# A change to a kernel

A Trainium2 kernel in raw Bass. Each change is traced through the code before it is run; then its result is given, and at the end why.

## The inputs

The reference program's inputs, by name, type and shape:

~~~text
L0_attn_x: float32 [4, 512, 128]
L0_attn_w_qkv: float32 [384, 128]
L0_attn_w_o: float32 [128, 128]
L0_ffn_Wqkv: float32 [6, 128, 3072]
L0_ffn_q_scale: float32 [6, 64]
L0_ffn_k_scale: float32 [6, 64]
L0_ffn_Wo: float32 [6, 1024, 128]
L0_ffn_ln_g: float32 [6, 128]
L0_ffn_ln_b: float32 [6, 128]
L0_ffn_W1: float32 [6, 128, 682]
L0_ffn_b1: float32 [6, 682]
L0_ffn_W2: float32 [6, 341, 128]
L0_ffn_b2: float32 [6, 128]
~~~

## The kernel

This version passes the check below. Parts that the changes do not touch are left out, as marked.

~~~python
from contextlib import ExitStack
import concourse.bass as bass
import numpy as np
from concourse import mybir
F32 = mybir.dt.float32
BF16 = mybir.dt.bfloat16
F32R = mybir.dt.float32r
ALU = mybir.AluOpType
ACT = mybir.ActivationFunctionType
AX_X = mybir.AxisListType.X
P = 128
SEQS, SEQ = 4, 512
TPS = SEQ // P
DEPTH = 6
PASSES = 2
HEADS, DH = 16, 64
INNER = HEADS * DH
HALF = INNER // 2
UH = HEADS // 2
PAIRS = UH // 2
WIN = 32
WPT = P // WIN
KEYS = 2 * WIN
HID = int(P * 4 * 2 / 3)
CHUNKS = [(c, min(P, HID - c)) for c in range(0, HID, P)]
NCH = len(CHUNKS)
UPS = 2 * TPS
UPL = UPS * SEQS
UPP = UPL * DEPTH
QK_SCALE = 8.0
SQUARE_SCALE = 256.0
SQUARE_FLOOR = 1e-24 * SQUARE_SCALE ** 2
EPS = 1e-5
MASKED = -1e30
ONE, DMA_ONE = 1, 16
BLOCKS = 6
HS = SEQ // 2
MEAN_AT, VAR_AT, SPREAD_AT, NORM_AT, GATED_AT, DOWN_AT, ADD_AT = 3, 4, 6, 7, 8, 9, 10
TAIL = UPS + 3
def rotary_base():
    half = np.arange(0, DH, 2, dtype=np.float32)
    inv_freq = (1.0 / np.float32(10000.0) ** (half / np.float32(DH))).astype(np.float32)
    t = np.arange(SEQ, dtype=np.float32)
    freqs = t[:, None] * inv_freq[None, :]
    freqs = np.concatenate([freqs, freqs], -1)
    base = (half + 0.4 * DH) / (1.4 * DH)
    power = (t - SEQ // 2) / (WIN // 2)
    scale = base[None, :].astype(np.float64) ** power[:, None]
    scale = np.concatenate([scale, scale], -1)
    cos, sin = np.cos(freqs.astype(np.float64)), np.sin(freqs.astype(np.float64))
    sign = np.where(np.arange(DH) < DH // 2, 1.0, -1.0)
    out = np.empty((2, 2, SEQ, DH))
    for qk, s in enumerate((scale, 1.0 / scale)):
        out[0, qk] = cos * s
        out[1, qk] = sin * s * sign
    out = out.reshape(2, 2, TPS, P, DH).transpose(3, 2, 0, 1, 4)
    return np.ascontiguousarray(0.5 * SQUARE_SCALE * out).astype(np.float32)
def score_mask():
    ws, hp, q, first, g, key = np.meshgrid(
        np.arange(2), np.arange(2), np.arange(WIN), np.arange(2), np.arange(2), np.arange(KEYS), indexing="ij")
    prev = key < WIN
    seen = np.where(prev, key >= q, key - WIN <= q)
    seen &= ~((first == 0) & (g == 0) & (ws == 0) & prev)
    return np.where(seen, 0.0, MASKED).reshape(P, 2, 2 * KEYS)
def build(nc, x, w_qkv, w_o, Wqkv, Wo, W1, W2, scales_dram, vecs_dram, rot_dram, mask_dram, ident_dram, out):
    ctx = ExitStack()
    with ctx:
        def sb(name, shape, dt=F32):
            return ctx.enter_context(nc.sbuf_tensor(name, shape, dt))
        def sem(name):
            return ctx.enter_context(nc.semaphore(name))
# ... lines 72 to 93 left out
        xs_lo = [sb(f"xs_lo{i}", [P, SEQ], F32R) for i in range(2)]
        sq = sb("sq", [P, 2 * UH, DH])
        rotated = sb("rotated", [P, 4, 2, UH, DH])
        rot_c = [rotated[:, h, :, :, :] for h in range(2)]
        rot_s = [rotated[:, 2 + h, :, :, :] for h in range(2)]
        xtok = rotated[:, 0:2, :, :, :].rearrange("p i a h d -> p (i a h d)").rearrange("p (n d) -> p n d", d=P)
        mac_fd = [rotated[:, s, 0, :, :].rearrange("p h d -> p (h d)") for s in range(SEQS)]
        mac_sq = [rotated[:, s, 1, :, :].rearrange("p h d -> p (h d)") for s in range(SEQS)]
        ss = [sb(f"ss{h}", [P, 2 * UH]) for h in range(2)]
        ss_floor = sb("ss_floor", [P, 2 * UH, 2])
        ss_log = sb("ss_log", [P, 2 * UH])
        guess = [sb(f"guess{h}", [P, 2 * UH]) for h in range(2)]
        three = sb("three", [P, 2 * UH])
        residue = sb("residue", [P, 2 * UH])
        rn = sb("rn", [P, 2 * UH])
        qt = [sb(f"qt{h}", [P, PAIRS, P]) for h in range(2)]
        kt = [sb(f"kt{h}", [P, PAIRS, WIN + SEQ]) for h in range(2)]
        vn = [sb(f"vn{h}", [P, UH, DH]) for h in range(2)]
        vs = [sb(f"vs{h}", [P, UH, DH]) for h in range(2)]
        vtail = [sb(f"vtail{h}", [P, UH, DH]) for h in range(2)]
        prob = [sb(f"prob{h}", [P, PAIRS * 2, KEYS]) for h in range(2)]
        row_max = [sb(f"row_max{h}", [P, PAIRS * 2]) for h in range(2)]
        den = sb("den", [P, PAIRS * 2])
        rden = [sb(f"rden{h}", [P, PAIRS * 2]) for h in range(2)]
# ... lines 118 to 133 left out
        woT = sb("woT", [P, P])
        hsum = sb("hsum", [P, SEQS])
        vsum = sb("vsum", [P, SEQS])
        tr0, tr1 = (ctx.enter_context(nc.psum_tensor(n, [P, 512], F32)) for n in ("tr0", "tr1"))
        s_ps, of_ps, qk_ps = (ctx.enter_context(nc.psum_tensor(n, [P, 2, 512], F32)) for n in ("s_ps", "of_ps", "qk_ps"))
        score_rows = s_ps[:, :, 0:PAIRS * KEYS].rearrange("p a (r k) -> p a r k", k=KEYS)
        o_ps = of_ps[:, :, 0:HS]
        f_ps = of_ps[:, :, HS:SEQ]
        wide = [tr0[:, :], tr1[:, :], s_ps[:, 0, :], s_ps[:, 1, :]]
        gated_up = [f_ps[:, 0, :], tr0[:, 0:HS], tr1[:, 0:HS]]
        gated_gate = [f_ps[:, 1, :], tr0[:, HS:SEQ], tr1[:, HS:SEQ]]
        consts_in = sem("consts_in")
        consts_ready = sem("consts_ready")
        zeros_ready = sem("zeros_ready")
        vecs_in = sem("vecs_in")
        x_in = sem("x_in")
        mid_w_in = sem("mid_w_in")
        block_in = [sem(f"block_in{i}") for i in range(2)]
        wo_in = sem("wo_in")
        w1_in = sem("w1_in")
# ... lines 154 to 160 left out
        xs_in = sem("xs_in")
        xs_hi_ready = sem("xs_hi_ready")
        xs_split = sem("xs_split")
        qk_ready = sem("qk_ready")
        v_ready = sem("v_ready")
        sq_ready = sem("sq_ready")
        summed = sem("summed")
        logs_ready = sem("logs_ready")
        guess_ready = sem("guess_ready")
        newton_step = sem("newton_step")
        ss_ready = sem("ss_ready")
        rot_parts = sem("rot_parts")
        rot_added = sem("rot_added")
        rn_ready = sem("rn_ready")
        qkn_ready = sem("qkn_ready")
        qtp_ready = sem("qtp_ready")
        ktp_ready = sem("ktp_ready")
        qt_ready = sem("qt_ready")
        kt_ready = sem("kt_ready")
# ... lines 180 to 185 left out
        pt_ready = sem("pt_ready")
# ... lines 187 to 210 left out
        hid_ready = sem("hid_ready")
# ... lines 212 to 230 left out
        def slots(p):
            return range(p * UPP - 2, (p + 1) * UPP + TAIL)
        def live(p, u):
            return p * UPP <= u < (p + 1) * UPP
        def ffn_of(p, n, at):
            it = (n - at) // UPS - 1
            return it if (n - at) % UPS == 0 and p * SEQS * DEPTH <= it < (p + 1) * SEQS * DEPTH else None
        def staged_for(p, n, at):
            it = n // UPS + 1
            return it if live(p, n) and n % UPS == at and it < (p + 1) * SEQS * DEPTH else None
        def layer_slot(p, n):
            return (n // UPL, n % UPL) if live(p, n) else (0, -1)
        def layers_done(p, it):
            return max(0, it - SEQS * (p * DEPTH) - SEQS + 1) + p * SEQS * DEPTH
        block = ctx.enter_context(nc.Block())
        @block.sync
        def _(sp):
            for released in (*vs_in, *vtail_in):
                sp.sem_inc(released, DMA_ONE)
            sp.dma_start(xtok[:, :, :], x.rearrange("(n p) d -> p n d", p=P)).then_inc(x_in, 16)
            sp.dma_start(ident[:, :], ident_dram).then_inc(consts_in, 16)
            def load_block(g, b):
                k = g * BLOCKS + b
                if k >= 2:
                    sp.wait_ge(wqkv_split, k - 1)
                sp.dma_start(staging[k % 2][:, :], Wqkv[g % DEPTH, :, b * HALF:(b + 1) * HALF]).then_inc(block_in[k % 2], 16)
            def load_wo(g):
                sp.wait_ge(y_ready, ONE + UPL * max(0, g - 1))
                sp.dma_start(wo[g % 2][:, :, :, :].rearrange("p h a n -> p (h a n)"), Wo[g % DEPTH, :, :]).then_inc(wo_in, 16)
            def load_w1(g):
                sp.wait_ge(w1_split, ONE + g)
                sp.dma_start(w1[:, :], W1[g % DEPTH, :, :]).then_inc(w1_in, 16)
            def load_w2(g):
                sp.wait_ge(fy_ready, ONE + SEQS * g)
                for j, (c, n) in enumerate(CHUNKS):
                    sp.dma_start(w2[0:n, j, :], W2[g % DEPTH, c:c + n, :]).then_inc(w2_in, 16)
            def stage_tokens(p, it):
                if it % (SEQS * DEPTH) < SEQS:
                    sp.wait_ge(mac_ready, SEQS * 2 * p + it % SEQS + 1)
                else:
                    sp.wait_ge(xa_ready, ONE + it - SEQS + 1)
                sp.wait_ge(xs_split, ONE + it)
                s = it % SEQS
                sp.dma_start(xs[0:DH, :], xa[0:DH, s, :]).then_inc(xs_in, 16)
                sp.dma_start(xs[DH:P, 1:SEQ], xa[DH:P, s, 0:SEQ - 1]).then_inc(xs_in, 16)
            def shift_ffn(it):
                sp.wait_ge(y_added, ONE + UPS * (it + 1))
                sp.wait_ge(fcen_ready, ONE + it)
                s = it % SEQS
                sp.dma_start(fs[0:DH, :], xa[0:DH, s, :]).then_inc(fs_in, 16)
                sp.dma_start(fs[DH:P, 1:SEQ], xa[DH:P, s, 0:SEQ - 1]).then_inc(fs_in, 16)
            def shift_values(U):
                TG, h = U // 2, U % 2
                sp.wait_ge(o_ready, ONE + max(0, U - 1))
                sp.wait_ge(vtail_in[h], TG * 16 + DMA_ONE)
                sp.dma_start(vs[h][0:WIN, :, :], vtail[h][0:WIN, :, :]).then_inc(vhead_in[h], 16)
                sp.wait_ge(vn_ready, ONE + U + 1)
                sp.dma_start(vs[h][WIN:P, :, :], vn[h][0:P - WIN, :, :]).then_inc(vs_in[h], 16)
                sp.wait_ge(vhead_in[h], TG * 16 + 16)
                sp.dma_start(vtail[h][0:WIN, :, :], vn[h][P - WIN:P, :, :]).then_inc(vtail_in[h], 16)
# ... lines 291 to 293 left out
            sp.dma_start(mask[:, :, :], mask_dram).then_inc(consts_in, 16)
            sp.dma_start(scales[:, :, :, :], scales_dram.unsqueeze(0).to_broadcast([P, DEPTH, 2, DH])).then_inc(vecs_in, 16)
            sp.dma_start(vecs[:, :, :], vecs_dram).then_inc(vecs_in, 16)
            sp.dma_start(wqkv_rows[:, :], w_qkv[2 * P:3 * P, :]).then_inc(mid_w_in, 16)
# ... lines 298 to 303 left out
            for p in range(PASSES):
                stage_tokens(p, p * SEQS * DEPTH)
                for n in slots(p):
                    if live(p, n):
                        shift_values(n)
                    if (it := staged_for(p, n, 0)) is not None:
                        stage_tokens(p, it)
                    if (it := ffn_of(p, n, MEAN_AT - 1)) is not None:
                        shift_ffn(it)
                    g, m = layer_slot(p, n)
                    if g + 1 < PASSES * DEPTH:
                        if m >= 0 and m % 4 == 0 and m // 4 < BLOCKS:
                            load_block(g + 1, m // 4)
                        if m == 5:
                            load_wo(g + 1)
                        if m == 13:
                            load_w1(g + 1)
                    if m == 12 and g > 0:
                        load_w2(g)
            sp.wait_ge(tokens_ready, SEQS)
            sp.dma_start(out.rearrange("(n p) d -> p n d", p=P), xtok[:, :, :]).then_inc(out_done, 16)
            sp.wait_ge(out_done, 16)
        @block.gpsimd
        def _(pool):
            for released in (rn_ready, rot_added, qkn_ready, probn_ready, w1_split, frstd_ready):
                pool.sem_inc(released, ONE)
            for h in range(2):
                nc.gpsimd.memset(vtail[h][:, :, :], 0.0).then_inc(zeros_ready, 1)
                nc.gpsimd.memset(kt[h][:, :, :], 0.0).then_inc(zeros_ready, 1)
            nc.gpsimd.memset(three[:, :], 3.0)
            nc.gpsimd.memset(ss_floor[:, :, :], SQUARE_FLOOR)
            nc.gpsimd.memset(mean_mat[:, :], 1.0 / P).then_inc(zeros_ready, 1)
            nc.gpsimd.memset(minus_half[:, :], -0.5).then_inc(zeros_ready, 1)
            nc.gpsimd.memset(xs[:, 0:1], 0.0).then_inc(zeros_ready, 1)
            nc.gpsimd.memset(fs[:, 0:1], 0.0).then_inc(zeros_ready, 1)
            pool.wait_ge(zeros_ready, 8)
            def split_low(g, b):
                k = g * BLOCKS + b
                pool.wait_ge(wqkv_hi_ready, k + 1)
                cols = slice(b * HALF, (b + 1) * HALF)
                nc.gpsimd.tensor_tensor(wqkv_lo[g % 2][:, cols], staging[k % 2][:, :], wqkv_hi[g % 2][:, cols], ALU.subtract
                                        ).then_inc(wqkv_split, 1)
            def split_w1(g):
                pool.wait_ge(w1_hi_ready, g + 1)
                nc.gpsimd.tensor_tensor(w1_lo[:, :], w1[:, :], w1_hi[:, :], ALU.subtract).then_inc(w1_split, 1)
            def rotary_tables(g, t):
                pool.wait_ge(rot_parts, ONE + UPL * max(0, g - 1))
                pool.wait_ge(vecs_in, 32)
                pool.wait_ge(consts_in, 48)
                nc.gpsimd.tensor_tensor(rot[g % 2][:, t, :, :, :].rearrange("p c a d -> p c (a d)"),
                                        rot_base[:, t, :, :, :].rearrange("p c a d -> p c (a d)"),
                                        scales[:, g % DEPTH, :, :].rearrange("p a d -> p (a d)").unsqueeze(1).to_broadcast([P, 2, 2 * DH]),
                                        ALU.mult).then_inc(rot_ready, 1)
            def add_rotated(U):
                pool.wait_ge(rot_parts, ONE + U + 1)
                h = U % 2
                nc.gpsimd.tensor_tensor(rot_c[h], rot_c[h], rot_s[h], ALU.add).then_inc(rot_added, 1)
            def scale_probs(U):
                h = U % 2
                pool.wait_ge(rden_ready, ONE + U + 1)
                nc.gpsimd.tensor_tensor(prob[h][:, :, :], prob[h][:, :, :],
                                        rden[h][:, :].unsqueeze(2).to_broadcast([P, 2 * PAIRS, KEYS]), ALU.mult
                                        ).then_inc(probn_ready, 1)
            def inverse_norms(U):
                h = U % 2
                pool.wait_ge(guess_ready, ONE + U + 1)
                nc.gpsimd.tensor_tensor(residue[:, :], guess[h][:, :], guess[h][:, :], ALU.mult).then_inc(newton_step, 1)
                pool.wait_ge(newton_step, 3 * U + 1)
                nc.gpsimd.tensor_tensor(residue[:, :], residue[:, :], ss[h][:, :], ALU.mult).then_inc(newton_step, 1)
                pool.wait_ge(newton_step, 3 * U + 2)
                nc.gpsimd.tensor_tensor(residue[:, :], three[:, :], residue[:, :], ALU.subtract).then_inc(newton_step, 1)
                pool.wait_ge(newton_step, 3 * U + 3)
                pool.wait_ge(qkn_ready, ONE + U)
                nc.gpsimd.tensor_tensor(rn[:, :], guess[h][:, :], residue[:, :], ALU.mult).then_inc(rn_ready, 1)
            def normalise(U):
                h = U % 2
                pool.wait_ge(rn_ready, ONE + U + 1)
                pool.wait_ge(rot_added, ONE + U + 1)
                folded = rot_c[h].rearrange("p a h d -> p (a h) d")
                nc.gpsimd.tensor_tensor(folded, folded, rn[:, :].unsqueeze(2).to_broadcast([P, 2 * UH, DH]), ALU.mult
                                        ).then_inc(qkn_ready, 1)
            def macaron_std(n):
                s = n % SEQS
                pool.wait_ge(mvar_ready, n + 1)
                nc.gpsimd.tensor_tensor(mac_rstd[:, s, :], mac_var[:, s, :], minus_half[:, 0:TPS], ALU.pow).then_inc(mrstd_ready, 1)
            for t in range(TPS):
                rotary_tables(0, t)
            for b in range(BLOCKS):
                split_low(0, b)
            for p in range(PASSES):
                for s in range(SEQS):
                    macaron_std(2 * p * SEQS + s)
                for n in slots(p):
                    if live(p, n - 1):
                        scale_probs(n - 1)
                    if live(p, n + 1):
                        inverse_norms(n + 1)
                        normalise(n + 1)
                    if (it := ffn_of(p, n, VAR_AT + 1)) is not None:
                        pool.wait_ge(fvar_ready, ONE + it + 1)
                        nc.gpsimd.tensor_tensor(rstd[:, :], var[:, :], minus_half[:, 0:TPS], ALU.pow).then_inc(frstd_ready, 1)
                    g, m = layer_slot(p, n)
                    if m == 11:
                        split_w1(g)
                    if g + 1 < PASSES * DEPTH:
                        if m >= 0 and m % 4 == 3 and m // 4 < BLOCKS:
                            split_low(g + 1, m // 4)
                        if m in (13, 17, 21, 25):
                            rotary_tables(g + 1, (m - 13) // 4)
                    if live(p, n + 2):
                        add_rotated(n + 2)
                if p == 0:
                    for s in range(SEQS):
                        macaron_std(SEQS + s)
        @block.scalar
        def _(act):
            for released in (sq_ready, qt_ready, kt_ready, prob_ready, pt_ready, vn_ready, ot_ready, fd_ready, fsq_ready,
                             fn_hi_ready, gate_ready, guess_ready, mask_ready):
                act.sem_inc(released, ONE)
            act.wait_ge(consts_in, 48)
# ... lines 424 to 427 left out
            def macaron_squares(n):
                s = n % SEQS
                act.wait_ge(mcen_ready, n + 1)
                nc.scalar.activation(mac_sq[s], wide[s][:, :], ACT.Square).then_inc(msq_ready, 1)
                nc.scalar.activation(mac_fd[s], wide[s][:, :], ACT.Copy).then_inc(mfd_ready, 1)
            def split_high(g, b):
                k = g * BLOCKS + b
                act.wait_ge(block_in[k % 2], 16 * (k // 2 + 1))
                act.wait_ge(v_ready, ONE + UPL * max(0, g - 1))
                nc.scalar.activation(wqkv_hi[g % 2][:, b * HALF:(b + 1) * HALF], staging[k % 2][:, :], ACT.Copy
                                     ).then_inc(wqkv_hi_ready, 1)
            def split_w1_high(g):
                act.wait_ge(w1_in, 16 * g + 16)
                act.wait_ge(gated_ps, ONE + 2 * NCH * SEQS * g)
                nc.scalar.activation(w1_hi[:, :], w1[:, :], ACT.Copy).then_inc(w1_hi_ready, 1)
            def tokens_high(it):
                act.wait_ge(xs_in, 32 * it + 32)
                act.wait_ge(v_ready, ONE + UPS * max(0, it - 1))
                nc.scalar.activation(xs_hi[it % 2][:, :], xs[:, :], ACT.Copy).then_inc(xs_hi_ready, 1)
            def squares(U):
                act.wait_ge(qk_ready, ONE + U + 1)
                act.wait_ge(summed, ONE + U)
                nc.scalar.activation(sq[:, :, :].rearrange("p a d -> p (a d)"), qk_ps[:, :, :].rearrange("p a n -> p (a n)"),
                                     ACT.Square, scale=SQUARE_SCALE).then_inc(sq_ready, 1)
            def first_guess(U):
                h = U % 2
                act.wait_ge(ss_ready, ONE + U + 1)
                nc.scalar.activation(ss_log[:, :], ss[h][:, :], ACT.Ln).then_inc(logs_ready, 1)
                act.wait_ge(logs_ready, U + 1)
                act.wait_ge(rn_ready, ONE + max(0, U - 1))
                nc.scalar.activation(guess[h][:, :], ss_log[:, :], ACT.Exp, scale=-0.5).then_inc(guess_ready, 1)
            def queries(U):
                act.wait_ge(qtp_ready, ONE + U + 1)
                act.wait_ge(s_ready, ONE + max(0, U - 1))
                nc.scalar.activation(qt[U % 2][:, :, :].rearrange("p a n -> p (a n)"), tr0[:, :], ACT.Copy).then_inc(qt_ready, 1)
            def keys(U):
                act.wait_ge(ktp_ready, ONE + U + 1)
                at = WIN + U // 2 % TPS * P
                nc.scalar.activation(kt[U % 2][:, :, at:at + P], tr1[:, :].rearrange("p (a n) -> p a n", a=PAIRS),
                                     ACT.Copy).then_inc(kt_ready, 1)
            def place_mask(U):
                act.wait_ge(dif_ready, ONE + U)
                nc.scalar.activation(s_ps[:, :, 0:PAIRS * KEYS].rearrange("p a (r k) -> p a r k", k=2 * KEYS),
                                     mask[:, min(U // 2 % TPS, 1), :].unsqueeze(1).unsqueeze(1).to_broadcast([P, 2, 2, 2 * KEYS]),
                                     ACT.Copy).then_inc(mask_ready, 1)
            def exps(U):
                act.wait_ge(dif_ready, ONE + U + 1)
                nc.scalar.activation(prob[U % 2][:, :, :], prob[U % 2][:, :, :], ACT.Exp, scale=QK_SCALE).then_inc(prob_ready, 1)
            def values(U):
                TG, h = U // 2, U % 2
                act.wait_ge(v_ready, ONE + U + 1)
                act.wait_ge(vs_in[h], TG * 16 + DMA_ONE)
                act.wait_ge(vtail_in[h], TG * 16 + DMA_ONE)
                act.wait_ge(o_ready, ONE + max(0, U - 1))
                nc.scalar.activation(vn[h][:, :, :], tr0[:, :].rearrange("p (h d) -> p h d", d=DH), ACT.Copy).then_inc(vn_ready, 1)
            def weights_out(U):
                act.wait_ge(ptp_ready, ONE + U + 1)
                act.wait_ge(o_ready, ONE + max(0, U - 1))
                nc.scalar.activation(pt[U % 2][:, :, :].rearrange("p a n -> p (a n)"), tr1[:, :], ACT.Copy).then_inc(pt_ready, 1)
            def outputs(U):
                act.wait_ge(o_ready, ONE + U + 1)
                act.wait_ge(y_ready, ONE + max(0, U - 1))
                nc.scalar.activation(ot[U % 2][:, :, :, :].rearrange("p g a q -> p g (a q)"), o_ps,
                                     ACT.Copy).then_inc(ot_ready, 1)
            def centred(it):
                act.wait_ge(fcen_ready, ONE + it + 1)
                nc.scalar.activation(fsq[:, :].rearrange("p (a n) -> p a n", a=2), f_ps, ACT.Square).then_inc(fsq_ready, 1)
                nc.scalar.activation(fd[:, :].rearrange("p (a n) -> p a n", a=2), f_ps, ACT.Copy).then_inc(fd_ready, 1)
            def normed_high(it):
                l = it // SEQS % DEPTH
                act.wait_ge(fn_ready, ONE + it + 1)
                act.wait_ge(gated_ps, ONE + 2 * NCH * it)
                nc.scalar.activation(fn_hi[:, :], fd[:, :], ACT.Identity, bias=vecs[:, l, 1:2]).then_inc(fn_hi_ready, 1)
            def gates(it):
                l = it // SEQS % DEPTH
                for i in range(2 * NCH):
                    j, (_, m) = i // 2, CHUNKS[i // 2]
                    k = 2 * NCH * it + i
                    act.wait_ge(gated_ps, ONE + k + 1)
                    act.wait_ge(hid_ready, ONE + max(0, k - 2))
                    nc.scalar.activation(gate[i % 3][0:m, :], gated_gate[i % 3][0:m, :], ACT.Gelu,
                                         bias=vecs[0:m, l, 3 + NCH + j:4 + NCH + j]).then_inc(gate_ready, 1)
            for b in range(BLOCKS):
                split_high(0, b)
            act.wait_ge(vecs_in, 32)
            nc.scalar.preload_act_table_set("natural_log_exp_and_others")
            for p in range(PASSES):
                for s in range(SEQS):
                    macaron_squares(2 * p * SEQS + s)
                act.wait_ge(zeros_ready, 8)
                tokens_high(p * SEQS * DEPTH)
                for n in slots(p):
                    after_gated = ffn_of(p, n - 1, GATED_AT) is not None
                    if live(p, n) and after_gated:
                        queries(n)
                        keys(n)
                    if live(p, n - 1):
                        exps(n - 1)
                    if live(p, n) and n > p * UPP:
                        place_mask(n)
                    if live(p, n + 2):
                        squares(n + 2)
                    if live(p, n) and not after_gated:
                        queries(n)
                        keys(n)
                    if live(p, n + 1):
                        first_guess(n + 1)
                    if live(p, n - 2):
                        outputs(n - 2)
                    if live(p, n):
                        values(n)
                    g, m = layer_slot(p, n)
                    if g + 1 < PASSES * DEPTH and m >= 0 and m % 4 == 2 and m // 4 < BLOCKS:
                        split_high(g + 1, m // 4)
                    if m == 10:
                        split_w1_high(g)
                    if (it := staged_for(p, n, 1)) is not None:
                        tokens_high(it)
                    if (it := ffn_of(p, n, MEAN_AT + 1)) is not None:
                        centred(it)
                    if (it := ffn_of(p, n, NORM_AT)) is not None:
                        normed_high(it)
                    if live(p, n - 1):
# ... lines 551 to 555 left out
                if p == 0:
# ... lines 557 to 559 left out
                    nc.scalar.activation(wvT[:, :], tr0[:, 0:P], ACT.Copy)
                    nc.scalar.activation(woT[:, :], tr0[:, P:2 * P], ACT.Copy).then_inc(tw_out, 1)
                    act.wait_ge(vsum_ps, 1)
                    nc.scalar.activation(vsum[:, :], tr1[:, 0:SEQS], ACT.Copy).then_inc(vsum_ready, 1)
            for s in range(SEQS):
                act.wait_ge(tx_ready, SEQS + s + 1)
# ... lines 566 to 568 left out
        def _(dve):
# ... lines 570 to 573 left out
            dve.wait_ge(zeros_ready, 8)
            nc.vector.tensor_tensor(centre_mat[:, :], ident[:, :], mean_mat[:, :], ALU.subtract).then_inc(consts_ready, 1)
            dve.wait_ge(vecs_in, 32)
            def macaron_variance(n):
                s = n % SEQS
                dve.wait_ge(mvarp_ready, n + 1)
                nc.vector.tensor_scalar(mac_var[:, s, :], wide[s][:, 0:TPS], EPS, None, ALU.add).then_inc(mvar_ready, 1)
            def macaron_out(n):
                s = n % SEQS
                dve.wait_ge(mrb_ready, n + 1)
                nc.vector.tensor_tensor(xa[:, s, :], mac_fd[s], wide[s][:, :], ALU.mult).then_inc(mac_ready, 1)
            def macaron_ln(n0):
                for s in range(SEQS):
                    macaron_variance(n0 + s)
                for s in range(SEQS):
                    macaron_out(n0 + s)
            def tokens_low(it):
                dve.wait_ge(xs_hi_ready, it + 1)
                nc.vector.tensor_tensor(xs_lo[it % 2][:, :], xs[:, :], xs_hi[it % 2][:, :].bitcast(F32), ALU.subtract
                                        ).then_inc(xs_split, 1)
            def rotate(U):
                h, t, g = U % 2, U // 2 % TPS, U // UPL
                dve.wait_ge(sq_ready, ONE + U + 1)
                dve.wait_ge(ktp_ready, ONE + max(0, U - 1))
                if U % UPL == 0:
                    dve.wait_ge(rot_ready, TPS * (g + 1))
                src = qk_ps[:, :, :].rearrange("p a (h d) -> p a h d", d=DH)
                def part(sin, lo, n):
                    return rot[g % 2][:, t, sin, :, lo:lo + n].unsqueeze(2).to_broadcast([P, 2, UH, n])
                nc.vector.tensor_tensor(rot_c[h], src, part(0, 0, DH), ALU.mult)
                H2 = DH // 2
                dve.wait_ge(rot_added, ONE + max(0, U - 1))
                for lo in (0, H2):
                    to = H2 - lo
                    last = nc.vector.tensor_tensor(rot_s[h][:, :, :, to:to + H2], src[:, :, :, lo:lo + H2], part(1, lo, H2), ALU.mult)
                last.then_inc(rot_parts, 1)
            def square_sums(U):
                h = U % 2
                dve.wait_ge(sq_ready, ONE + U + 1)
                dve.wait_ge(ss_ready, ONE + U)
                nc.vector.tensor_reduce(ss_floor[:, :, 0], sq[:, :, :], AX_X, ALU.add).then_inc(summed, 1)
                dve.wait_ge(summed, ONE + U + 1)
                dve.wait_ge(rn_ready, ONE + max(0, U - 1))
                nc.vector.tensor_reduce(ss[h][:, :], ss_floor[:, :, :], AX_X, ALU.max).then_inc(ss_ready, 1)
            def row_maxima(U):
                dve.wait_ge(s_ready, ONE + U + 1)
                nc.vector.tensor_reduce(row_max[U % 2][:, :].rearrange("p (a r) -> p a r", a=2), score_rows, AX_X, ALU.max
                                        ).then_inc(max_ready, 1)
            def differences(U):
                dve.wait_ge(max_ready, ONE + U + 1)
                dve.wait_ge(ptp_ready, ONE + max(0, U - 1))
                top = row_max[U % 2][:, :].rearrange("p (a r) -> p a r", a=2)
                nc.vector.tensor_tensor(prob[U % 2][:, :, :].rearrange("p (a r) k -> p a r k", a=2), score_rows,
                                        top.unsqueeze(3).to_broadcast([P, 2, PAIRS, KEYS]), ALU.subtract).then_inc(dif_ready, 1)
            def prob_sums(U):
                h = U % 2
                dve.wait_ge(prob_ready, ONE + U + 1)
                dve.wait_ge(rden_ready, ONE + U)
                nc.vector.tensor_reduce(den[:, :], prob[h][:, :, :], AX_X, ALU.add).then_inc(den_ready, 1)
                dve.wait_ge(den_ready, U + 1)
                dve.wait_ge(probn_ready, ONE + max(0, U - 1))
                nc.vector.reciprocal(rden[h][:, :], den[:, :]).then_inc(rden_ready, 1)
            def add_output(U):
                dve.wait_ge(y_ready, ONE + U + 1)
                dve.wait_ge(y_added, ONE + U)
                s, t = U // UPS % SEQS, U // 2 % TPS
                cols = xa[:, s, t * P:(t + 1) * P]
                nc.vector.tensor_tensor(cols, tr0[:, 0:P], cols, ALU.add).then_inc(y_added, 1)
            def variance(it):
                dve.wait_ge(fvarp_ready, ONE + it + 1)
                nc.vector.tensor_scalar(var[:, :], f_ps[:, 0, 0:TPS], EPS, None, ALU.add).then_inc(fvar_ready, 1)
            def spread(it):
                l = it // SEQS % DEPTH
                dve.wait_ge(frb_ready, ONE + it + 1)
                halves = fd[:, :].rearrange("p (a n) -> p a n", a=2)
                nc.vector.scalar_tensor_tensor(halves, halves, vecs[:, l, 0:1], f_ps, ALU.mult, ALU.mult).then_inc(fn_ready, 1)
            def normed_low(it):
                l = it // SEQS % DEPTH
                dve.wait_ge(fn_hi_ready, ONE + it + 1)
                nc.vector.scalar_tensor_tensor(fn_lo[:, :], fd[:, :], vecs[:, l, 1:2], fn_hi[:, :].bitcast(F32), ALU.add, ALU.subtract
                                               ).then_inc(fn_split, 1)
            def hidden(it):
                l = it // SEQS % DEPTH
                for i in range(2 * NCH):
                    j, (_, m) = i // 2, CHUNKS[i // 2]
                    half = slice((i % 2) * HS, (i % 2 + 1) * HS)
                    dve.wait_ge(gate_ready, ONE + 2 * NCH * it + i + 1)
                    nc.vector.scalar_tensor_tensor(hid[j][0:m, half], gated_up[i % 3][0:m, :], vecs[0:m, l, 3 + j:4 + j],
                                                   gate[i % 3][0:m, :], ALU.add, ALU.mult).then_inc(hid_ready, 1)
            def add_ffn(it):
                l, s = it // SEQS % DEPTH, it % SEQS
                dve.wait_ge(fy_ready, ONE + it + 1)
                halves = xa[:, s, :].rearrange("p (a n) -> p a n", a=2)
                nc.vector.scalar_tensor_tensor(halves, f_ps, vecs[:, l, 2:3], halves, ALU.add, ALU.add).then_inc(xa_ready, 1)
            for p in range(PASSES):
                if p == 0:
# ... lines 670 to 672 left out
                for n in slots(p):
                    if live(p, n - 1):
                        prob_sums(n - 1)
                    if (it := staged_for(p, n, 2)) is not None:
                        tokens_low(it)
                    if (it := ffn_of(p, n, VAR_AT + 1)) is not None:
                        variance(it)
                    if (it := ffn_of(p, n, SPREAD_AT + 1)) is not None:
                        spread(it)
                    if (it := ffn_of(p, n, NORM_AT + 1)) is not None:
                        normed_low(it)
                    if (it := ffn_of(p, n, ADD_AT)) is not None:
                        add_ffn(it)
                    if live(p, n + 2):
                        rotate(n + 2)
                    if live(p, n):
                        row_maxima(n)
                        differences(n)
                    if live(p, n - 2):
                        add_output(n - 2)
                    if (it := ffn_of(p, n, GATED_AT)) is not None:
                        hidden(it)
                    if live(p, n + 2):
                        square_sums(n + 2)
                dve.wait_ge(xa_ready, ONE + SEQS * DEPTH * (p + 1))
                for s in range(SEQS):
                    nc.vector.scalar_tensor_tensor(x0[:, s, :], xa[:, s, :], 0.5, x0[:, s, :], ALU.mult, ALU.add
                                                   ).then_inc(x0_ready, 1)
                if p == 0:
                    macaron_ln(SEQS)
                    dve.wait_ge(mac_ready, 2 * SEQS)
                    nc.vector.tensor_reduce(hsum[:, :], xa[:, :, :], AX_X, ALU.add).then_inc(hsum_ready, 1)
                    dve.wait_ge(ymid_ps, 1)
                    dve.wait_ge(x0_ready, 2 * SEQS)
                    nc.vector.tensor_tensor(x0[:, :, :], x0[:, :, :], f_ps[:, 0, 0:SEQS].unsqueeze(2).to_broadcast([P, SEQS, SEQ]), ALU.add
                                            ).then_inc(x0_ready, SEQS)
                    dve.wait_ge(x0_ready, 3 * SEQS)
        @block.tensor
        def _(pe):
# ... lines 712 to 737 left out
            def project(dst, U, part):
                it, h, g, t = U // UPS, U % 2, U // UPL, U // 2 % TPS
                tok = slice(t * P, (t + 1) * P)
                hi, lo = xs_hi[it % 2][:, tok], xs_lo[it % 2][:, tok]
                cols = slice(part * INNER + h * HALF, part * INNER + (h + 1) * HALF)
                nc.tensor.matmul(dst, hi, wqkv_hi[g % 2][:, cols], start=True, stop=False)
                nc.tensor.matmul(dst, hi, wqkv_lo[g % 2][:, cols], start=False, stop=False)
                return nc.tensor.matmul(dst, lo, wqkv_hi[g % 2][:, cols], start=False, stop=True)
            def project_qk(U):
                pe.wait_ge(rot_parts, ONE + U)
                if U % UPS == 0:
                    pe.wait_ge(xs_split, ONE + U // UPS + 1)
                if U % UPL == 0:
                    pe.wait_ge(wqkv_split, BLOCKS * (U // UPL + 1))
                project(qk_ps[:, 0, :], U, 0)
                project(qk_ps[:, 1, :], U, 1).then_inc(qk_ready, 1)
            def project_v(U):
                pe.wait_ge(qt_ready, ONE + U + 1)
                project(tr0[:, :], U, 2).then_inc(v_ready, 1)
            def query_heads(p, U):
                h = U % 2
                pe.wait_ge(qkn_ready, ONE + U + 1)
                if live(p, U - 3):
                    pe.wait_ge(y_added, ONE + U - 2)
                else:
                    pe.wait_ge(vn_ready, ONE + U)
                if (it := ffn_of(p, U - 1, GATED_AT)) is not None:
                    pe.wait_ge(hid_ready, ONE + 2 * NCH * it + 5)
                for a in range(PAIRS):
                    last = nc.tensor.transpose(tr0[:, a * P:(a + 1) * P],
                                               rot_c[h][:, 0, 2 * a:2 * a + 2, :].rearrange("p h d -> p (h d)"), ident[:, :])
                last.then_inc(qtp_ready, 1)
            def key_heads(p, U):
                h = U % 2
                if live(p, U - 2):
                    pe.wait_ge(pt_ready, ONE + U - 1)
                else:
                    pe.wait_ge(kt_ready, ONE + U)
                if (it := ffn_of(p, U - 1, GATED_AT)) is not None:
                    pe.wait_ge(hid_ready, ONE + 2 * NCH * (it + 1))
                for a in range(PAIRS):
                    last = nc.tensor.transpose(tr1[:, a * P:(a + 1) * P],
                                               rot_c[h][:, 1, 2 * a:2 * a + 2, :].rearrange("p h d -> p (h d)"), ident[:, :])
                last.then_inc(ktp_ready, 1)
            def scores(U):
# ... lines 783 to 788 left out
                else:
                    pe.wait_ge(mask_ready, ONE + U - U // UPP)
                pe.wait_ge(kt_ready, ONE + U + 1)
                for a1 in range(2):
# ... lines 793 to 804 left out
            def prob_major(p, U):
                pe.wait_ge(probn_ready, ONE + U + 1)
                if live(p, U + 1):
                    pe.wait_ge(kt_ready, ONE + U + 2)
                else:
                    pe.wait_ge(pt_ready, ONE + U)
                for a in range(PAIRS):
                    last = nc.tensor.transpose(tr1[:, a * P:(a + 1) * P],
                                               prob[U % 2][:, 2 * a:2 * a + 2, :].rearrange("p g k -> p (g k)"), ident[:, :])
                last.then_inc(ptp_ready, 1)
            def weigh_values(p, U):
# ... lines 816 to 820 left out
                if (it := ffn_of(p, n, GATED_AT + 1)) is not None:
                    pe.wait_ge(hid_ready, ONE + 2 * NCH * (it + 1))
                if (it := ffn_of(p, n, ADD_AT)) is not None:
                    pe.wait_ge(xa_ready, ONE + it + 1)
                pe.wait_ge(pt_ready, ONE + U + 1)
                pe.wait_ge(vs_in[h], TG * 16 + 16 + DMA_ONE)
                pe.wait_ge(vhead_in[h], TG * 16 + 16)
# ... lines 828 to 851 left out
            def centre(it):
                pe.wait_ge(fs_in, 32 * it + 32)
                pe.wait_ge(xa_ready, ONE + it)
                for i in range(2):
                    last = nc.tensor.matmul(f_ps[:, i, :], centre_mat[:, :], fs[:, i * HS:(i + 1) * HS], start=True, stop=True)
                last.then_inc(fcen_ready, 1)
            def variances(it):
                pe.wait_ge(fd_ready, ONE + it + 1)
                for c in range(TPS):
                    last = nc.tensor.matmul(f_ps[:, 0, c:c + 1], fsq[:, c * P:(c + 1) * P], mean_mat[:, 0:1], start=True, stop=True)
                last.then_inc(fvarp_ready, 1)
            def spread(it):
                pe.wait_ge(frstd_ready, ONE + it + 1)
                for c in range(TPS):
                    last = nc.tensor.matmul(f_ps[:, c // 2, c % 2 * P:(c % 2 + 1) * P], rstd[:, c:c + 1].to_broadcast([P, P]), ident[:, :],
                                            start=True, stop=True)
                last.then_inc(frb_ready, 1)
            def gated(p, n, it):
                pe.wait_ge(fn_split, ONE + it + 1)
                pe.wait_ge(w1_split, ONE + it // SEQS + 1)
                for i in range(2 * NCH):
                    c, m = CHUNKS[i // 2]
                    half = slice((i % 2) * HS, (i % 2 + 1) * HS)
                    if i == 1:
                        pe.wait_ge(y_added, ONE + min(n - 1, (p + 1) * UPP))
                    if i == 2:
                        pe.wait_ge(pt_ready, ONE + min(n, (p + 1) * UPP))
                    if i >= 3:
                        pe.wait_ge(hid_ready, ONE + 2 * NCH * it + i - 2)
                    for part in range(2):
                        dst = (gated_gate if part else gated_up)[i % 3][0:m, :]
                        cols = slice(part * HID + c, part * HID + c + m)
                        nc.tensor.matmul(dst, w1_hi[:, cols], fn_hi[:, half], start=True, stop=False)
                        nc.tensor.matmul(dst, w1_hi[:, cols], fn_lo[:, half], start=False, stop=False)
                        last = nc.tensor.matmul(dst, w1_lo[:, cols], fn_hi[:, half], start=False, stop=True)
                    last.then_inc(gated_ps, 1)
            def down(p, n, it):
                pe.wait_ge(ot_ready, ONE + min(n - 1, (p + 1) * UPP))
                pe.wait_ge(w2_in, 16 * NCH * (it // SEQS + 1))
                pe.wait_ge(hid_ready, ONE + 2 * NCH * (it + 1))
                for j, (c, m) in enumerate(CHUNKS):
                    for i in range(2):
                        last = nc.tensor.matmul(f_ps[:, i, :], w2[0:m, j, :], hid[j][0:m, i * HS:(i + 1) * HS],
                                                start=j == 0, stop=j == NCH - 1)
                last.then_inc(fy_ready, 1)
            for p in range(PASSES):
                macaron_ln(2 * p * SEQS)
                pe.wait_ge(mac_ready, 2 * p * SEQS + SEQS)
                for n in slots(p):
                    after_gated = (it := ffn_of(p, n - 1, GATED_AT)) is not None
                    if after_gated and not live(p, n):
                        pe.wait_ge(hid_ready, ONE + 2 * NCH * (it + 1))
                    if live(p, n + 2):
                        project_qk(n + 2)
# ... lines 906 to 927 left out
                if p == 0:
# ... lines 929 to 931 left out
                    nc.tensor.transpose(tr0[:, 0:P], wqkv_rows[:, :], ident[:, :])
                    nc.tensor.transpose(tr0[:, P:2 * P], wo_rows[:, :], ident[:, :]).then_inc(tw_ready, 1)
                    pe.wait_ge(tw_out, 1)
                    pe.wait_ge(hsum_ready, 1)
                    nc.tensor.matmul(tr1[:, 0:SEQS], wvT[:, :], hsum[:, :], start=True, stop=True).then_inc(vsum_ps, 1)
                    pe.wait_ge(vsum_ready, 1)
                    nc.tensor.matmul(f_ps[:, 0, 0:SEQS], woT[:, :], vsum[:, :], start=True, stop=True).then_inc(ymid_ps, 1)
            for s in range(SEQS):
                pe.wait_ge(x0_ready, 3 * SEQS + s + 1)
# ... lines 941 to 943 left out
def layer_vectors(ln_g, ln_b, b1, b2):
    out = np.zeros((P, DEPTH, 3 + 2 * NCH), np.float32)
    for i, v in enumerate((ln_g, ln_b, b2)):
        out[:, :, i] = v.T
    for part in range(2):
        for j, (c, n) in enumerate(CHUNKS):
            out[0:n, :, 3 + part * NCH + j] = b1[:, part * HID + c:part * HID + c + n].T
    return out
def wo_rows_by_pair(w):
    return w.reshape(DEPTH, HEADS // 2, P, P).transpose(0, 2, 1, 3).reshape(DEPTH, P, -1)
def kernel(**inputs):
# ... lines 955 to 975 left out
    args = [nc.dram_tensor(name, a.shape, mybir.dt.from_np(a.dtype), kind="ExternalInput").ap()
            for name, a in arrays.items()]
    out = nc.dram_tensor("out", (SEQS * SEQ, P), F32, kind="ExternalOutput").ap()
# ... lines 979 to 982 left out
~~~

## The check

Each version is built for the chip and then run in the instruction-level simulator with its race detector on. The run must end, and the outputs must be finite and agree with the reference within bounds. A version can fail by a data race, a semaphore race, a deadlock, NaN or inf, wrong values, a read of memory that it has not written, or a refusal by the build. The simulator fills memory that was never written with NaN and refuses most reads of bytes that still belong to an earlier tile.

## Change 1, to the kernel above

~~~diff
--- before.py
+++ after.py
@@ -103,7 +103,7 @@
         ss_floor = sb("ss_floor", [P, 2 * UH, 2])
         ss_log = sb("ss_log", [P, 2 * UH])
         guess = [sb(f"guess{h}", [P, 2 * UH]) for h in range(2)]
-        three = sb("three", [P, 2 * UH])
+        guess_sq = [sb(f"guess_sq{h}", [P, 2 * UH]) for h in range(2)]
         residue = sb("residue", [P, 2 * UH])
         rn = sb("rn", [P, 2 * UH])
         qt = [sb(f"qt{h}", [P, PAIRS, P]) for h in range(2)]
@@ -167,6 +167,7 @@
         summed = sem("summed")
         logs_ready = sem("logs_ready")
         guess_ready = sem("guess_ready")
+        guess_squared = sem("guess_squared")
         newton_step = sem("newton_step")
         ss_ready = sem("ss_ready")
         rot_parts = sem("rot_parts")
@@ -330,7 +331,6 @@
             for h in range(2):
                 nc.gpsimd.memset(vtail[h][:, :, :], 0.0).then_inc(zeros_ready, 1)
                 nc.gpsimd.memset(kt[h][:, :, :], 0.0).then_inc(zeros_ready, 1)
-            nc.gpsimd.memset(three[:, :], 3.0)
             nc.gpsimd.memset(ss_floor[:, :, :], SQUARE_FLOOR)
             nc.gpsimd.memset(mean_mat[:, :], 1.0 / P).then_inc(zeros_ready, 1)
             nc.gpsimd.memset(minus_half[:, :], -0.5).then_inc(zeros_ready, 1)
@@ -366,15 +366,11 @@
                                         ).then_inc(probn_ready, 1)
             def inverse_norms(U):
                 h = U % 2
-                pool.wait_ge(guess_ready, ONE + U + 1)
-                nc.gpsimd.tensor_tensor(residue[:, :], guess[h][:, :], guess[h][:, :], ALU.mult).then_inc(newton_step, 1)
-                pool.wait_ge(newton_step, 3 * U + 1)
-                nc.gpsimd.tensor_tensor(residue[:, :], residue[:, :], ss[h][:, :], ALU.mult).then_inc(newton_step, 1)
-                pool.wait_ge(newton_step, 3 * U + 2)
-                nc.gpsimd.tensor_tensor(residue[:, :], three[:, :], residue[:, :], ALU.subtract).then_inc(newton_step, 1)
-                pool.wait_ge(newton_step, 3 * U + 3)
+                pool.wait_ge(guess_squared, U + 1)
+                nc.gpsimd.tensor_tensor(residue[:, :], guess_sq[h][:, :], ss[h][:, :], ALU.mult).then_inc(newton_step, 1)
+                pool.wait_ge(newton_step, U + 1)
                 pool.wait_ge(qkn_ready, ONE + U)
-                nc.gpsimd.tensor_tensor(rn[:, :], guess[h][:, :], residue[:, :], ALU.mult).then_inc(rn_ready, 1)
+                nc.gpsimd.scalar_tensor_tensor(rn[:, :], residue[:, :], 3.0, guess[h][:, :], ALU.subtract, ALU.mult).then_inc(rn_ready, 1)
             def normalise(U):
                 h = U % 2
                 pool.wait_ge(rn_ready, ONE + U + 1)
@@ -456,6 +452,8 @@
                 act.wait_ge(logs_ready, U + 1)
                 act.wait_ge(rn_ready, ONE + max(0, U - 1))
                 nc.scalar.activation(guess[h][:, :], ss_log[:, :], ACT.Exp, scale=-0.5).then_inc(guess_ready, 1)
+                act.wait_ge(guess_ready, ONE + U + 1)
+                nc.scalar.activation(guess_sq[h][:, :], guess[h][:, :], ACT.Square).then_inc(guess_squared, 1)
             def queries(U):
                 act.wait_ge(qtp_ready, ONE + U + 1)
                 act.wait_ge(s_ready, ONE + max(0, U - 1))
~~~

### Trace

1. Hunks in order.
- Buffers: `three` (`[P, 16]` fp32, 64 bytes per partition) goes; `guess_sq[0]` and `guess_sq[1]` of that shape come.
- Semaphores: `guess_squared` is added and starts at 0.
- Pool setup: `nc.gpsimd.memset(three[:, :], 3.0)` goes; it carried no increment.
- `inverse_norms`: the wait on `guess_ready` becomes `guess_squared >= U + 1`. The squaring and the `three` subtraction leave Pool, along with two `newton_step` waits. `newton_step` now rises by 1 per U, and the last instruction becomes a `scalar_tensor_tensor` with immediate 3.0, `ALU.subtract`, `ALU.mult`.
- `first_guess`: ScalarE gains a wait on `guess_ready` and a `Square` into `guess_sq[h]`.

2. Setup counts. Does removing the memset disturb `zeros_ready >= 8`? Increments are 2 for `vtail`, 2 for `kt`, then `mean_mat`, `minus_half`, `xs` and `fs`: 8. The removed line counted for nothing there. No printed line reads `three` any more. Net growth is 64 bytes per partition, too small to matter to a total that cannot be formed here.

3. Semaphore arithmetic on ScalarE. `guess_ready` is in ScalarE's released list, so it starts at 1. At U=0 the `Exp` brings it to 2, and the new wait asks for `ONE + 0 + 1` = 2. At U=100 it asks 102, which is what the `Exp` of U=100 gives. At the last U, 2*UPP-1 = 383 (UPS 8, UPL 32, UPP 192), it asks 385, met by the last `Exp`. Only this engine's preceding instruction can reach the value, so the wait is neither early nor endless. It orders the `Square` read of `guess[h]` after the `Exp` write by completion.

4. `guess_squared` starts at 0 and is absent from the released list. U=0 gives 1, and Pool asks `U + 1` = 1; U=383 asks 384 and gets it. Each U is passed once: `live(p, n + 1)` gates both `first_guess(n + 1)` and `inverse_norms(n + 1)`, pass 0 covering 0..191 and pass 1 192..383. No offset differs between passes.

5. What did the removed `guess_ready` wait on Pool protect? It ordered reads of `guess[h]` and, through `logs_ready` and `ss_ready`, of `ss[h]`. The new chain is `ss_ready` to `Ln`, `logs_ready` to `Exp`, `guess_ready` to `Square`, `guess_squared` to Pool. Each link is a wait on the producer's own increment. So `pool.wait_ge(guess_squared, U + 1)` covers `guess_sq[h]`, `guess[h]` and `ss[h]` alike.

6. Overwrites two units later. Can ScalarE overwrite `guess_sq[h]` while Pool still reads the older value? Before the `Exp` of U stands `act.wait_ge(rn_ready, ONE + max(0, U - 1))`. `rn_ready` starts at 1 and the rn of unit k brings it to k+2. At U=2 the wait is for 2, so rn of unit 0 has completed. Pool issued that rn only after `newton_step >= 1`, meaning the read of `guess_sq[0]` had completed. The `Square` of U=2 follows that wait on ScalarE. `guess[h]` is covered by the same line. `ss[h]` is rewritten by VectorE after its own wait at the same value, so it also follows both Pool instructions.

7. `residue` and `rn` are single buffers. `newton_step` counts 1 per U and Pool asks `U + 1`: 1 at U=0, 384 at U=383. This closes the read of `residue` in the new rn. For the next overwrite, `normalise(U)` waits `rn_ready >= ONE + U + 1`, reached only when rn of U completed, and `inverse_norms(U + 1)` follows on the same queue. `rn` itself is rewritten after `qkn_ready >= ONE + U`, kept in place, which means the previous normalise has completed. The Trainium skill's GPSIMD page warns that consecutive Pool instructions are no barrier between cores; here every dependence has a semaphore and stays on the same partitions.

8. Does the extra ScalarE instruction deadlock? It waits only for the `Exp` directly ahead. Pool waits for ScalarE's unit n+1, whose `first_guess` needs `rn_ready` only up to unit n-1, finished on Pool a slot earlier. No cycle is added.

9. Values. The old line was guess * (three - residue). The new one is `(residue - 3.0) * guess`, by the operand order that the kernel's VectorE calls of the same form show. That is the exact negative of the old rn. Does this give wrong values? `folded = rot_c[h].rearrange("p a h d -> p (a h) d")` has 16 rows, `a=0` queries and `a=1` keys, and one `rn` scales both. `query_heads` transposes `a=0`, `key_heads` `a=1`, so both `qt` and `kt` carry a minus sign. The score is a product of the two, and (-1)(-1) restores it, including keys of the previous window, negated in their own unit. The zeros first placed in `kt` are unaffected. `place_mask` is additive on the score and does not depend on the sign. Body lines of `scores` are left out; a query-key product is what the buffers and mask show. Values `vn` never meet `rn`.

10. Square on ScalarE. The kernel already interleaves `ACT.Square` in `squares` with Ln and Exp. The value stays finite: `ss` is floored at `SQUARE_FLOOR`, about 6.6e-20, so guess is at most about 4e9 and its square about 1.5e19, inside fp32. The product with `ss` is near 1.

11. Legality of `nc.gpsimd.scalar_tensor_tensor`. Operands are SBUF, fp32, `[P, 16]`, and the scalar is an immediate. Pool's ban on PSUM is not touched. The Trainium skill does not say whether this form is refused on Pool; the printed kernel uses it only on VectorE. This stays an open risk of a refusal, with no line showing one.

12. Weighing. The riskiest new access is Pool's read of `guess[h]` without its former direct wait, closed by `act.wait_ge(guess_ready, ONE + U + 1)` ahead of the `Square` that raises `guess_squared`. The sign flip cancels in the scores. The remaining doubt is the Pool form of the instruction. The forecast is a pass.

Verdict before the run: it passes the check (chance of passing: 73 in 100).

### Result

The version was refused by the build.

~~~text
ValueError: I-3437: Engine Pool is invalid for TensorScalarPtr instruction. Must be DVE. A scalar_tensor_tensor runs only on the Vector engine (DVE), and the compiler refuses the program. Use nc.vector.scalar_tensor_tensor
  line 977, in kernel: build(nc, *args, out)
  line 327, in build: @block.gpsimd
  line 396, in _: inverse_norms(n + 1)
  line 373, in inverse_norms: nc.gpsimd.scalar_tensor_tensor(rn[:, :], residue[:, :], 3.0, guess[h][:, :], ALU.subtract, ALU.mult).then_inc(rn_ready, 1)
~~~

## Trying a fix

The message rejects the instruction behind `scalar_tensor_tensor`, TensorScalarPtr, on engine Pool, and says it must be on DVE. Line 373 of the trace is the new last instruction of `inverse_norms`, reached from `inverse_norms(n + 1)` at line 396. Step 11 of the trace left exactly this form as an open risk. The change brought it in when it fused the subtraction of 3.0 with the product by `guess[h]`. No other printed `nc.gpsimd` call has the form. The repair must form the same factor with instructions Pool already uses here: a `tensor_tensor` subtraction from a buffer of threes, then a `tensor_tensor` product, with a counted wait between them. Moving the fused form to VectorE would need a new cross-engine handoff; this repair stays in Pool's queue and keeps the squaring on ScalarE.

~~~diff
--- before.py
+++ after.py
@@ -105,4 +105,5 @@
         guess = [sb(f"guess{h}", [P, 2 * UH]) for h in range(2)]
         guess_sq = [sb(f"guess_sq{h}", [P, 2 * UH]) for h in range(2)]
+        three = sb("three", [P, 2 * UH])
         residue = sb("residue", [P, 2 * UH])
         rn = sb("rn", [P, 2 * UH])
@@ -332,4 +333,5 @@
                 nc.gpsimd.memset(vtail[h][:, :, :], 0.0).then_inc(zeros_ready, 1)
                 nc.gpsimd.memset(kt[h][:, :, :], 0.0).then_inc(zeros_ready, 1)
+            nc.gpsimd.memset(three[:, :], 3.0)
             nc.gpsimd.memset(ss_floor[:, :, :], SQUARE_FLOOR)
             nc.gpsimd.memset(mean_mat[:, :], 1.0 / P).then_inc(zeros_ready, 1)
@@ -369,7 +371,9 @@
                 pool.wait_ge(guess_squared, U + 1)
                 nc.gpsimd.tensor_tensor(residue[:, :], guess_sq[h][:, :], ss[h][:, :], ALU.mult).then_inc(newton_step, 1)
-                pool.wait_ge(newton_step, U + 1)
+                pool.wait_ge(newton_step, 2 * U + 1)
+                nc.gpsimd.tensor_tensor(residue[:, :], three[:, :], residue[:, :], ALU.subtract).then_inc(newton_step, 1)
+                pool.wait_ge(newton_step, 2 * U + 2)
                 pool.wait_ge(qkn_ready, ONE + U)
-                nc.gpsimd.scalar_tensor_tensor(rn[:, :], residue[:, :], 3.0, guess[h][:, :], ALU.subtract, ALU.mult).then_inc(rn_ready, 1)
+                nc.gpsimd.tensor_tensor(rn[:, :], guess[h][:, :], residue[:, :], ALU.mult).then_inc(rn_ready, 1)
             def normalise(U):
                 h = U % 2
~~~

Pool now issues only `tensor_tensor` forms that the passing kernel had. `newton_step` rises by two per unit, so the waits ask 1 and 2 at U=0, 767 and 768 at U=383. The second wait orders both steps on `residue` before the product, and `rn` has its old sign again. The new risk is space: `three` adds 64 bytes per partition to a total that cannot be formed here. A fault hidden behind the early refusal is possible but unlikely. Chance of passing: 91 in 100.

The patched version passed the check.

The run confirms the repaired Pool chain, `guess_squared` and the space for both additions; the patched version was not run on a chip. The patch cures the fault for the check. It gives up the fused step and the removal of `three`: Pool has three arithmetic instructions per unit, not two. "Pool now issues only `tensor_tensor` forms" is false: it also issues `nc.gpsimd.memset`. "The repair must" is too strong, since VectorE was another place.

## Why change 1 failed

The rule comes from the message: the build accepts a `scalar_tensor_tensor` on the Vector engine alone. The pairing of engine and instruction decides, whatever the shapes, values or semaphore order. Before the change, Pool subtracted from `three` and multiplied by `guess[h]` in two separate `tensor_tensor` calls, a form that builds there, and that kept these lines clear of the rule.

On a chip. The build refuses this version, so no program exists and nothing reaches a chip.

The trace in hindsight. Step 11 reached the right line and stopped short, leaving "an open risk"; step 12 still forecast a pass, in effect assuming without support that a form legal on VectorE builds on Pool. The printed code gave a warning: every other such call, in `spread`, `normed_low`, `hidden`, `add_ffn` and the `x0` update, is `nc.vector`, while Pool's printed two-input arithmetic is all `tensor_tensor`, even where a constant 3.0 needed a whole tile, `three`. That pattern is evidence and not proof; the engine rule itself settles the case.

Step 8 has a slip: at slot n `first_guess(n + 1)` needs `rn_ready` at n + 1, reached by unit n - 1, which Pool handles at slot n - 2, two slots earlier. The order holds all the same.

The patched version ran the chain through `guess_squared` that steps 3 to 6 traced, and passed. It put the old sign back and counts `newton_step` by two, so the sign argument of step 9 and the count of one per U in step 7 were not tested by any run.

To carry over. When a change gives an engine an instruction form that it did not issue before, check that the build accepts that form on that engine before tracing its order or values; `scalar_tensor_tensor` is refused on any engine but the Vector engine.
